# A change to a kernel

A Trainium2 kernel in raw Bass. Each change is traced through the code before it is run; then its result is given, and at the end why.

## The inputs

From the reference program:

~~~python
kernel_name = 'mk_seq_postln_d2_jaxref_r8_2f73bf'
~~~

The reference program's inputs, by name, type and shape:

~~~text
L0_attn_x: float32 [4, 1024, 128]
L0_attn_w_qkv: float32 [128, 384]
L0_attn_b_qkv: float32 [384]
L0_attn_w_proj: float32 [128, 128]
L0_attn_b_proj: float32 [128]
L0_ffn_Wr: float32 [128, 8]
L0_ffn_br: float32 [8]
L0_ffn_W1: float32 [8, 128, 512]
L0_ffn_b1: float32 [8, 512]
L0_ffn_W2: float32 [8, 512, 128]
L0_ffn_b2: float32 [8, 128]
L1_attn_Wq: float32 [128, 128]
L1_attn_bq: float32 [128]
L1_attn_Wk: float32 [128, 128]
L1_attn_bk: float32 [128]
L1_attn_Wv: float32 [128, 128]
L1_attn_bv: float32 [128]
L1_attn_Wo: float32 [128, 128]
L1_attn_bo: float32 [128]
L1_ffn_router_w: float32 [32, 128]
L1_ffn_router_bias: float32 [32]
L1_ffn_gate_w: float32 [32, 128, 128]
L1_ffn_up_w: float32 [32, 128, 128]
L1_ffn_down_w: float32 [32, 128, 128]
L1_ffn_sgate_w: float32 [512, 128]
L1_ffn_sup_w: float32 [512, 128]
L1_ffn_sdown_w: float32 [128, 512]
~~~

## The kernel

This version passes the check below. Parts that the changes do not touch are left out, as marked.

~~~python
import numpy as np
from collections import deque, namedtuple
from contextlib import ExitStack
import concourse.bass as bass
from concourse import mybir
fp32 = mybir.dt.float32
bf16 = mybir.dt.bfloat16
i32 = mybir.dt.int32
u32 = mybir.dt.uint32
ALU = mybir.AluOpType
ACT = mybir.ActivationFunctionType
AX = mybir.AxisListType
P = 128
BATCH, SEQ, C = 4, 1024, 128
N = BATCH * SEQ
TILES = N // P
TB = SEQ // P
HALF = 512
HEADS, HD = 16, 8
EPS = 1e-5
STEPS_A = 4
E0, H0, K0 = 8, 512, 2
CAP = int(np.ceil(1.2 * N / E0))
SLOTS0 = -(-CAP // P) * P
SLOT_TILES = E0 * SLOTS0 // P
# ... lines 26 to 43 left out
    def __init__(self, engine, sem, base=0):
        self.engine, self.sem, self.base, self.count = engine, sem, base, 0
# ... lines 46 to 50 left out
    def __init__(self, engine, sem, count=0):
        self.engine, self.sem, self.count = engine, sem, count
# ... lines 53 to 67 left out
class Spaced:
    def __init__(self, pool, landed):
        self.pool, self.landed, self.count = pool, landed, 0
    def start(self, **transfer):
# ... lines 72 to 74 left out
        self.pool.indirect_dma_start(oob_is_err=False, **transfer).then_inc(self.landed[u], 16)
# ... lines 76 to 84 left out
    def sb(self, name, shape, dt=fp32):
        return self.ctx.enter_context(self.nc.sbuf_tensor(name, shape, dt))
    def sem(self, name):
        taken = self.ctx.enter_context(self.nc.semaphore(name))
        self.sems.append(taken)
        return taken
# ... lines 91 to 94 left out
        M = Mem(nc, ctx)
        filled, shaped = M.sem("filled"), M.sem("shaped")
        G.spent = M.sems
# ... lines 98 to 127 left out
def emit_norm_vector(dve, G, order, i, y, stats, mv, var_eps, rstd, out_tile):
    emit_norm_moments(dve, G, order, y, stats, mv, var_eps)
    return emit_norm_scale(dve, G, i, y, mv, rstd, out_tile)
def emit_norm_moments(dve, G, order, y, stats, mv, var_eps):
    for t in range(TB - 1):
        dve.bn_stats(stats[:, t, :], y(t))
    order.done(dve.bn_stats(stats[:, TB - 1, :], y(TB - 1)))
    dve.memset(var_eps[:, 0:1], 0.0)
    for t in range(TB - 1):
        dve.bn_aggr(mv[:, t, :], stats[:, t, :])
    order.done(dve.bn_aggr(mv[:, TB - 1, :], stats[:, TB - 1, :]))
# ... lines 139 to 141 left out
    last = None
    for t in range(TB):
        last = dve.tensor_scalar(out_tile(t), y(t), mv[:, t, 0:1], rstd[:, t:t + 1],
                                 ALU.subtract, ALU.mult)
# ... lines 146 to 149 left out
def stage_linear_attention(nc, G, I, R):
# ... lines 151 to 154 left out
    with ExitStack() as ctx:
        M = Mem(nc, ctx)
        w_qkv, w_proj = M.sb("wqkv_sb", [P, 3 * C]), M.sb("wproj_sb", [P, C])
        bq, bkv, bproj = M.sb("bq_sb", [P, 1]), M.sb("bkv_sb", [P, KV]), M.sb("bproj_sb", [P, C])
        w_r, b_r = M.sb("wr_sb", [P, E0]), M.sb("br_sb", [P, E0])
# ... lines 160 to 169 left out
        stats, mv = M.sb("stats", [P, TB, 6]), M.sb("mv", [P, TB, 2])
# ... lines 171 to 188 left out
        def rounds(engine, first, back, last):
            first(0)
# ... lines 191 to 195 left out
        with nc.Block() as block:
            @block.sync
            def _(sp):
# ... lines 199 to 206 left out
                sp.dma_start(b_r[:], I["br"].to_broadcast([P, E0])).then_inc(more_weights, 16)
# ... lines 208 to 226 left out
            def _(pe):
# ... lines 228 to 258 left out
                def logits(i):
                    for t in range(TB):
                        if t % 4 == 0:
                            pe.wait_ge(xT_copied, i * 2 + t // 4 + 1)
                        mm = pe.matmul(B[7][:, t * E0:(t + 1) * E0], xT_new[:, t * P:(t + 1) * P], w_r[:],
# ... lines 264 to 294 left out
                def first(i):
# ... lines 296 to 303 left out
                rounds(pe, first, back, last)
# ... lines 305 to 357 left out
            def _(dve):
# ... lines 359 to 389 left out
                def last(i):
                    dve.wait_ge(logits_psum, i + 1)
                    dve.tensor_tensor(G.logits0[:, tiles(i), :],
                                      B[7][:, 0:TB * E0].rearrange("p (t e) -> p t e", e=E0),
                                      b_r[:, None, :].to_broadcast([P, TB, E0]), ALU.add).then_inc(logits_done, 1)
# ... lines 395 to 399 left out
                def back(i, before, more):
# ... lines 401 to 423 left out
                    for t in range(TB):
                        done = dve.bn_stats(stats[:, t, :], y[:, t, :])
# ... lines 426 to 428 left out
                    for t in range(TB):
                        done = dve.bn_aggr(mv[:, t, :], stats[:, t, :])
# ... lines 431 to 440 left out
                def first(i):
# ... lines 442 to 444 left out
                rounds(dve, first, back, last)
class Router:
    PARTS = (0, TILES - TB), (TILES - TB, TILES)
    def __init__(self, M, G, experts, chosen, name):
        self.E, self.K, self.G = experts, chosen, G
# ... lines 450 to 468 left out
def emit_softmax_topk(dve, order, R, logits, turn):
    first, last = R.PARTS[turn]
    part, each = slice(first, last), range(first, last)
    across = R.total[:, part, None].to_broadcast([P, last - first, R.E])
# ... lines 473 to 487 left out
        last = dve.tensor_tensor(R.onehot[:, k], R.G.iota_eb[:, None, 0:R.E].to_broadcast([P, TILES, R.E]),
                                 R.across(R.top_at_f[:, :, k]), ALU.is_equal)
# ... lines 490 to 510 left out
        last = dve.tensor_copy(R.by_expert[:, :, c * per:c * per + w],
                               total_bank[c][:, 0:w * R.E].rearrange("p (t e) -> p e t", e=R.E))
# ... lines 513 to 518 left out
        last = dve.tensor_tensor(R.position[:, c * per:c * per + w, :],
                                 before_bank[c][:, 0:w * R.E].rearrange("p (t e) -> p t e", e=R.E),
                                 R.by_expert[:, :, c * per:c * per + w].rearrange("p e t -> p t e"), ALU.add)
# ... lines 522 to 525 left out
def stage_route0(nc, G, I, R, W, S):
    BITS = 30
    with ExitStack() as ctx:
        M = Mem(nc, ctx)
        gate = M.sb("gate_of", [P, TILES, E0])
# ... lines 531 to 533 left out
        first_of = M.sb("first_of", [P, E0])
        count, tried, spread = M.sb("count", [P, 3]), M.sb("tried", [P, 3]), M.sb("spread", [P, E0])
# ... lines 536 to 538 left out
        above, equal, taken = [M.sb(name, [P, TILES, E0], bf16) for name in ("above", "equal", "taken")]
        limit, room = M.sb("limit", [P, E0]), M.sb("room", [P, E0])
# ... lines 541 to 543 left out
        row = M.sb("row_of", [P, K0, TILES])
        row_i, lane_i, slot_i = [M.sb(name, [P, K0, TILES], i32) for name in ("row_i", "lane_i", "slot_i")]
        lane, slot = M.sb("lane_of", [P, K0, TILES], bf16), M.sb("slot_of", [P, K0, TILES], bf16)
        in_slot = M.sb("in_slot", [P, K0, TILES, SLOT_TILES], bf16)
        in_lane = M.sb("in_lane", [P, K0, TILES, P], bf16)
        whose = M.sb("whose", [P, K0, TILES, 2, SLOT_TILES], bf16)
# ... lines 550 to 554 left out
        over = lambda v: v[:, None, :].to_broadcast([P, TILES, E0])
        with nc.Block() as block:
            @block.sync
            def _(sp):
                sp.dma_start(same_expert[:], I["c_same_expert"]).then_inc(loaded, 16)
                sp.dma_start(first_of[:], I["c_first_of"]).then_inc(loaded, 16)
                sp.dma_start(R.goes_on[:].rearrange("p e t -> p (e t)"),
                             I["c_goes_on"][:, 0:E0 * TILES].to_broadcast([P, E0 * TILES])).then_inc(loaded, 16)
# ... lines 563 to 574 left out
            def _(pe):
# ... lines 576 to 585 left out
                pe.matmul(B[1][:, 0:E0], G.ones[:], spread[:], start=True, stop=True).then_inc(limit_psum, 1)
# ... lines 587 to 591 left out
                for k in range(K0):
                    for half in range(HALVES):
                        pe.wait_ge(lanes_done, k * HALVES + half + 1)
                        for t in range(half * each, (half + 1) * each):
                            mm = pe.matmul(B[7][:, 0:2 * SLOT_TILES], in_lane[:, k, t, :],
                                           whose[:, k, t].rearrange("p x s -> p (x s)"),
                                           start=(k == 0 and t == 0), stop=(k == K0 - 1 and t == TILES - 1))
                mm.then_inc(owner_psum, 1)
            @block.vector
            def _(dve):
# ... lines 602 to 630 left out
                order.done(dve.tensor_copy(limit[:], B[1][:, 0:E0]))
# ... lines 632 to 635 left out
                order.done(dve.tensor_reduce(room[:], B[4][:, 0:R.cols].rearrange("p (t e) -> p e t", e=E0), AX.X, ALU.add))
# ... lines 637 to 641 left out
                order.done(dve.tensor_scalar(limit[:], G.iota_e[:, 0:E0], float(SLOTS0), OUT_OF_RANGE, ALU.mult, ALU.add))
# ... lines 643 to 645 left out
                for k in range(K0):
# ... lines 647 to 655 left out
                for k in range(K0):
# ... lines 657 to 665 left out
                order.done(dve.tensor_scalar(row[:], row[:], float(E0 * SLOTS0 - 1), None, ALU.min))
# ... lines 667 to 687 left out
def stage_experts0(nc, G, I, S, W):
    HC = H0 // P
    ST = SLOTS0 // P
    FIRST = min(SLOTS0, HALF)
    PARTS = ((0, FIRST), (FIRST, SLOTS0))
    RING = 3
    with ExitStack() as ctx:
        M = Mem(nc, ctx)
# ... lines 696 to 698 left out
        xT = [M.sb(f"exT_{u}", [P, SLOTS0]) for u in two]
        hT = M.sb("hT", [P, HC, SLOTS0])
# ... lines 701 to 705 left out
        with nc.Block() as block:
            @block.gpsimd
            def _(pool):
                spaced = Spaced(pool, landed)
                for e in range(E0):
                    if e >= RING:
                        pool.wait_ge(xT_psum, e - RING + 1)
                    for s in range(ST):
                        spaced.start(out=rows[e % RING][:, s, :], out_offset=None, in_=G.x_dram,
                                     in_offset=bass.IndirectOffsetOnAxis(ap=G.token0[:, e * ST + s:e * ST + s + 1], axis=0),
                                     bounds_check=N - 1)
            @block.sync
            def _(sp):
                def keep(e):
                    sp.dma_start(G.expert_out0[e * SLOTS0:(e + 1) * SLOTS0, :].rearrange("(s p) c -> p s c", p=P),
                                 y[e % 2][:]).then_inc(y_kept[e % 2], 16)
                for e in range(2, E0):
# ... lines 723 to 727 left out
                for e in range(E0 - 2, E0):
                    sp.wait_ge(y_done, e + 1)
                    keep(e)
                for u in two:
                    sp.wait_ge(y_kept[u], E0 // 2 * 16)
            @block.tensor
            def _(pe):
# ... lines 735 to 743 left out
                for e in range(E0):
# ... lines 745 to 757 left out
                    if e + 1 < E0:
# ... lines 759 to 770 left out
            def _(act):
# ... lines 772 to 777 left out
                for e in range(E0):
# ... lines 779 to 788 left out
                    if e + 1 < E0:
                        copy(e + 1)
            @block.vector
            def _(dve):
                for e in range(E0):
# ... lines 794 to 804 left out
def emit_combine_load(sp, b, got, here, expert_out, choices):
    rows, part = SEQ * choices, SEQ * choices // LOAD_PARTS
    for q in range(LOAD_PARTS):
        t = slice(q * TB // LOAD_PARTS, (q + 1) * TB // LOAD_PARTS)
        sp.dma_start(got[:, t].rearrange("p t k c -> p t (k c)"),
                     expert_out[bass.ds(b * rows + q * part, part), :]
                     .rearrange("(t p k) c -> p t (k c)", p=P, k=choices)).then_inc(here, 16)
def emit_product(engine, b, got, gate, k):
    return engine.tensor_tensor(got[:, :, k, :], got[:, :, k, :], gate[:, tiles(b), k:k + 1].to_broadcast([P, TB, C]), ALU.mult)
# ... lines 814 to 835 left out
    def next(self, by=1):
# ... lines 837 to 865 left out
def emit_load_direct(sp, G, Q, which, part):
    heads = Q.parts[which][0:GH * HD, part, :]
    rows = (G.qa, G.ka)[which][0]
    for copy in range(3):
        first = (copy * 3 * HD + part) if which == 0 else (part * 3 * HD + copy)
        sp.dma_start(rows[first:first + 3 * HD - 2:3], heads).then_inc(G.here[0], 16)
def schedule(first, more, more2):
# ... lines 873 to 878 left out
    for k in range(K):
# ... lines 880 to 884 left out
        if k == AT_OUT and not first:
# ... lines 886 to 912 left out
QKV_AT, SCALE_AT, PARTS_AT, REST_AT = 4, 1, (11, 12, 14, 15), (12, 13, 15, 16)
# ... lines 914 to 946 left out
class Chain:
    def __init__(self, M, G):
        self.G, self.bank = G, G.bank[7]
# ... lines 950 to 954 left out
        self.stats, self.mv = M.sb("side_stats", [P, TB, 6]), M.sb("side_mv", [P, TB, 2])
# ... lines 956 to 981 left out
        self.var_done, self.norm_done, self.scaled = [
            [M.sem(f"{name}_{x}") for x in "qr"] for name in ("var_done", "norm_done", "scaled")]
# ... lines 984 to 989 left out
    def x(self, b):
        return self.G.x_rows[:, tiles(b), :]
# ... lines 992 to 1009 left out
def emit_side_tensor(pe, S, Q, unit):
    kind, b, c = unit
    G, bank = S.G, S.bank_of(unit)
# ... lines 1013 to 1020 left out
    if kind == "turn_x":
        pe.wait_ge(S.scaled[0], b * TB + 4 * c + 4)
# ... lines 1023 to 1041 left out
    elif kind == "turn_new":
        pe.wait_ge(S.scaled[1], (b + 1) * TB if b == BATCH - 1 else b * TB + 4 * c + 4)
# ... lines 1044 to 1056 left out
def emit_side_scalar(act, S, Q, unit):
# ... lines 1058 to 1072 left out
    elif kind == "q":
        if b:
            act.wait_ge(Q.part_done[0], b * 3)
        act.activation(Q.full[0][:, half], S.bank_of(unit), ACT.Identity, bias=Q.b_q_scaled[:], scale=SCORE_SCALE).then_inc(S.side_read, 1)
    elif kind == "k":
        if b:
            act.wait_ge(Q.part_done[1], b * 3)
        act.activation(Q.full[1][:, half], S.bank_of(unit), ACT.Identity, bias=S.b_k[:]).then_inc(S.side_read, 1)
def emit_scale(act, S, x, b, y, first, count):
    act.wait_ge(S.norm_done[x], b + 1)
    for t in range(first, first + count):
        act.activation(S.G.x_rows[:, b * TB + t, :], y(t), ACT.Identity, bias=S.shift[x][:, t:t + 1],
                       scale=S.rstd[x][:, t:t + 1]).then_inc(S.scaled[x], 1)
def emit_part(act, S, Q, s, b, j):
# ... lines 1087 to 1092 left out
    act.activation(Q.parts[s][:, j, :], Q.full[s][:], ACT.Copy).then_inc(Q.part_done[s], 1)
def emit_rest(engine, S, Q, s, b):
    engine.wait_ge(Q.part_done[s], b * 3 + 1)
    engine.tensor_tensor(Q.full[s][:], Q.full[s][:], Q.parts[s][:, 0, :], ALU.subtract).then_inc(Q.rest_done[s], 1)
def emit_last_part(engine, S, Q, s, b):
    engine.wait_ge(Q.part_done[s], b * 3 + 2)
    engine.tensor_tensor(Q.parts[s][:, 2, :], Q.full[s][:], Q.parts[s][:, 1, :], ALU.subtract).then_inc(Q.part_done[s], 1)
def emit_exp1(act, S, b):
    act.wait_ge(S.exp_in, b + 1)
    act.activation(S.prob[:], S.prob[:], ACT.Exp).then_inc(S.exp_out, 1)
def emit_norm(pool, S, x, b):
    pool.wait_ge(S.var_done[x], b + 1)
    if b:
        pool.wait_ge(S.scaled[x], b * TB)
    pool.tensor_tensor(S.rstd[x][:], S.var_eps[x][:], S.G.minus_half[:, 0:TB], ALU.pow).then_inc(S.rstd_done[x], 1)
    pool.wait_ge(S.rstd_done[x], b + 1)
    pool.tensor_tensor(S.shift[x][:], S.less_mean[x][:], S.rstd[x][:], ALU.mult).then_inc(S.norm_done[x], 1)
def emit_bias(pool, S, b):
    S.written(pool, ("turn_x", b, 1))
    pool.tensor_tensor(S.x(b), S.x(b), S.b_o[:, None, :].to_broadcast([P, TB, C]), ALU.add).then_inc(S.biased, 1)
# ... lines 1113 to 1124 stand in the diff
                                            in1=got[:, t, 0, :] if k else x[:, t, :], op0=ALU.mult, op1=ALU.add)
# ... lines 1126 to 1138 stand in the diff
    pool.wait_ge(Q.summed, before + 1)
    pool.tensor_tensor(got[:, :, 0, :], got[:, :, 0, :], S.x(b), ALU.add).then_inc(Q.summed, 1)
    pool.wait_ge(Q.summed, before + 3)
    pool.tensor_tensor(got[:, :, 0, :], got[:, :, 0, :], got[:, :, 1, :], ALU.add).then_inc(Q.summed, 1)
def scatter_args(S, b, k, t):
    G = S.G
    return dict(out=G.sorted1, out_offset=bass.IndirectOffsetOnAxis(ap=G.to_row1[:, b * TB + t, k:k + 1], axis=0),
                in_=S.x(b)[:, t, :], in_offset=None, bounds_check=ROWS1 - 1)
def wait_rows(pool, S, b, k):
    if k == 0:
        pool.wait_ge(S.scaled[1], (b + 1) * TB)
    if k == 0 and b == BATCH // 2:
        pool.wait_ge(S.ends_cleared, E1 * 16)
    pool.wait_ge(S.rows_ready, b * K1 + k + 1)
def load_ends(nc, S, part, first, last, which):
    _, at = nc.values_load_multi_w_load_instructions(
        S.end_row[0:1, part, first:last], engines=(which,), min_val=0, max_val=E1 * REGION - P,
# ... lines 1156 to 1163 left out
def emit_scatter1(pool, S, b, k, t):
    pool.indirect_dma_start(oob_is_err=False, **scatter_args(S, b, k, t)).then_inc(S.scattered[b // 2], 16)
def measure(dve, S, order, x, b, y):
    if b:
        dve.wait_ge(S.norm_done[x], b)
    if x:
        S.read_past(dve, ("proj", b, 1))
    for t in range(TB):
        last = dve.bn_stats(S.stats[:, t, :], y(t))
        if t == TB - 1:
            order.mark(last)
        yield
    order.ready()
    yield from aggregate(dve, S, order, x, b)
def aggregate(dve, S, order, x, b):
    for t in range(TB):
        last = dve.bn_aggr(S.mv[:, t, :], S.stats[:, t, :])
# ... lines 1181 to 1227 left out
        last = dve.max(S.top[:, t, :], S.prob[:, t, :])
# ... lines 1229 to 1233 left out
        last = dve.max_index(S.top_at[:, t, :], S.top[:, t, :], S.prob[:, t, :])
# ... lines 1235 to 1242 left out
        last = dve.tensor_tensor(S.onehot[:, k], S.G.iota_eb[:, None, :].to_broadcast(wide),
                                 S.G.chosen1[:, tiles(b), k, None].to_broadcast(wide), ALU.is_equal)
# ... lines 1245 to 1249 left out
        last = dve.tensor_tensor(S.mask[:] if k == K1 - 1 else S.member[:], S.onehot[:, 0] if k == 1 else S.member[:],
                                 S.onehot[:, k], ALU.add)
# ... lines 1252 to 1278 left out
    G = S.G
# ... lines 1280 to 1302 left out
PART_TILES = 2 * SEQ * K1 // P + E1
def part_tiles(dve, S, order, part):
    tiles_now = S.tiles[:, part, 0:E1]
    first = S.start0 if part == 0 else S.start_b
    order.mark(dve.tensor_tensor(S.tiles_f[:], S.start[:], first[:], ALU.subtract))
# ... lines 1308 to 1320 left out
        order.mark(dve.scalar_tensor_tensor(out=S.start_b[:], in0=tiles_now, scalar=float(P), in1=S.start0[:],
                                            op0=ALU.mult, op1=ALU.add))
# ... lines 1323 to 1328 left out
def tile_table(dve, S, order, part):
    tiles_now, earlier = S.tiles[:, part, 0:E1], S.tiles[:, 0, :]
    table, delta = S.table[:, part, :], S.delta[:, part, :]
    first = S.start0 if part == 0 else S.start_b
# ... lines 1333 to 1353 left out
    order.mark(dve.tensor_tensor(delta, S.tiles_f[:], first[:], ALU.subtract))
# ... lines 1355 to 1366 left out
    G, wide = S.G, [P, TB * K1, E1]
# ... lines 1368 to 1388 left out
    def add(self, work):
        self.waiting.append(work)
    def advance(self, count):
        for _ in range(count):
            while self.waiting:
                if next(self.waiting[0], self) is self:
                    self.waiting.popleft()
                else:
                    break
    def drain(self):
        while self.waiting:
            self.advance(1)
class Qkv:
    def __init__(self, M, room):
        taken = 0
        def take(width):
# ... lines 1405 to 1421 stand in the diff
        Q = Qkv(M, G.w_gu)
        qa, ka, here = G.qa, G.ka, G.here
        probs = [M.sb(f"probs{b}", [P, GH, HALF]) for b in range(PRING)]
        outT = [M.sb(f"outT{c}", [P, HALF]) for c in range(2)]
        v_wide = [M.sb(f"v_wide{b}", [P, TB, GH, WIDTH]) for b in range(BUFS)]
        maxima, neg_max = M.sb("maxima", [P, 2, GH, TB]), M.sb("neg_max", [P, TB * GH])
        max_parts, max_rest = M.sb("max_parts", [TB * GH, 3, P], bf16), M.sb("max_rest", [TB * GH, P])
        recips = [M.sb(f"recip{c}", [P, 4, GH, 2]) for c in range(2)]
        max_here = [M.sem(f"max_rows_here{b}") for b in range(BUFS)]
        preset, blanked = M.sem("preset"), M.sem("v_blanked")
        scores, exps, pv = M.sem("scores"), M.sem("exps"), M.sem("pv")
        small, small_read, out_read, split = M.sem("small"), M.sem("small_read"), M.sem("out_read"), M.sem("split")
        order_sem, rows_done, neg_done = M.sem("order"), M.sem("rows_done"), M.sem("neg_done")
        PS, B = G.psum, G.bank
        Q.small_read = small_read
        SMALL, OUT = (4, 5), 6
# ... lines 1438 to 1443 left out
        with nc.Block() as block:
            @block.sync
            def _(sp):
                def keep_parts(b):
                    for j in range(3):
                        for s, store in enumerate((G.q_steps, G.k_steps)):
                            sp.wait_ge(Q.part_done[s], b * 3 + j + 1)
# ... lines 1451 to 1454 left out
                for j in range(3):
                    sp.wait_ge(Q.part_done[0], j + 1)
                    emit_load_direct(sp, G, Q, 0, j)
# ... lines 1458 to 1461 left out
                def body(s, base, odd, flags):
                    first, more, more2 = flags
                    b, quarter = divmod(s.n, QUARTERS)
                    if more2:
                        if not first:
# ... lines 1467 to 1475 left out
                    if GU_FROM <= s.n < GU_FROM + 4:
                        if s.n == GU_FROM:
                            sp.wait_ge(Q.parts_kept, BATCH * 96)
                            sp.wait_ge(S.scaled[0], BATCH * TB)
                        part = tiles(s.n - GU_FROM, E1 // 4 * 2 * H1)
                        sp.dma_start(G.w_gu[:, part], I["gu"][:, part]).then_inc(G.experts_loaded, 16)
                    if s.n == STEPS - 3:
                        sp.wait_ge(S.ends_done, 1)
                        emit_clear_ends(nc, sp, G, S, 0)
                    if s.n == STEPS - 2:
                        sp.wait_ge(pv, (STEPS - 2) * SLOTS)
                        sp.dma_start(G.w_down[:], I["down"]).then_inc(G.experts_loaded, 16)
                    if more:
                        emit_max_rows(sp, s.next())
                    if b and quarter == QUARTERS - 1:
                        keep_xT(b - 1)
                run_steps(sp, body)
                sp.wait_ge(S.xT_kept, (BATCH - 1) * 16)
# ... lines 1494 to 1501 stand in the diff
                    gather(0, t)
                pool.memset(maxima[:], -3.0e38).then_inc(preset, 1)
                for start in (S.start0, S.start):
                    pool.iota(start[:], pattern=[[REGION, E1]], base=0, channel_multiplier=0,
# ... lines 1506 to 1513 stand in the diff
                    S.read_past(pool, ("v", n // QUARTERS, 1))
                    if n >= BUFS:
                        pool.wait_ge(pv, (n - BUFS + 1) * SLOTS)
                    pool.tensor_copy(v_wide[n % BUFS][:, :, :, PAD:PAD + HD + 1],
                                     Q.v_rows[n // QUARTERS % 2][:, n % QUARTERS]).then_inc(Q.widened, 1)
                def finish(b, r, g):
                    f = FINISH[b]
                    if r == f.moments[1] + 1:
                        emit_norm(pool, S, 1, b)
                    k, t = divmod(r - f.scatter, TB)
                    if 0 <= r - f.scatter < f.paced:
                        if t == 0:
                            wait_rows(pool, S, b, k)
                        pool.wait_ge(exps, 2 * g)
                        emit_scatter1(pool, S, b, k, t)
                widen(0)
                emit_norm(pool, S, 0, 1)
                for g in range(STEPS * SLOTS):
# ... lines 1532 to 1539 left out
                    if b + 2 < BATCH and GATHER_AT <= r < GATHER_AT + TB * K0:
                        t, k = divmod(r - GATHER_AT, K0)
                        if r == GATHER_AT:
                            pool.wait_ge(S.scaled[0], (b + 2) * TB)
# ... lines 1544 to 1547 left out
                    if b + 2 < BATCH and r == NORM_AT:
                        emit_norm(pool, S, 0, b + 2)
# ... lines 1550 to 1643 left out
                            if pair is not None:
                                emit_scores(s, k, pair)
                        if k:
                            emit_pv(s, k - 1)
                        elif not flags[0]:
                            before = Step(s.n - 1, (s.buf - 1) % BUFS, 0)
                            emit_pv(before, SLOTS - 1)
                        for what in behind:
                            emit_small(base + n, (odd + n) % 2, s, what)
                            n += 1
                        if s.n * SLOTS + k in SIDE_AT:
                            emit_side_tensor(pe, S, Q, SIDE_AT[s.n * SLOTS + k])
                base = run_steps(pe, body)
                last = Step(STEPS - 1, (STEPS - 1) % BUFS, 0)
                emit_pv(last, SLOTS - 1)
                emit_small(base, base % 2, last, ("out", 0, 0))
            @block.scalar
# ... lines 1661 to 1677 stand in the diff
                        act.wait_ge(small, base_of[n])
                    act.activation(outT[n % 2][:], B[OUT], ACT.Copy).then_inc(out_read, 1)
                def beside(g):
                    b, r = divmod(g, BATCH_SLOTS)
# ... lines 1682 to 1688 stand in the diff
                    if b:
                        f = FINISH[b - 1]
                        if f.scale <= r < f.scale + TB // f.each:
                            emit_scale(act, S, 1, b - 1, lambda t: G.x_rows[:, (b - 1) * TB + t, :], f.each * (r - f.scale), f.each)
                        if r == f.exp:
                            emit_exp1(act, S, b - 1)
                def body(s, base, odd, flags):
                    for k in range(SLOTS):
                        c, j = EXP_UNITS[k]
                        q0 = max(c * HALF, j * P)
                        w = (c + 1) * HALF - q0
                        if k >= PRING or not flags[0]:
                            act.wait_ge(pv, s.n * SLOTS + k - PRING + 1)
                        for pair in range(2):
                            act.wait_ge(scores, s.n * (2 * SLOTS) + 2 * k + pair + 1)
                            act.activation(probs[k % PRING][:, 2 * pair:2 * pair + 2, 0:w],
# ... lines 1705 to 1712 left out
            def _(dve):
                order = Later(dve, S.steps)
                queue = Queue()
# ... lines 1716 to 1724 left out
                queue.add(aggregate(dve, S, order, 0, 0))
                queue.drain()
# ... lines 1727 to 1761 left out
                        qt, seg, h0, heads, width = u
                        dve.tensor_reduce(maxima[:, seg, h0:h0 + heads, qt],
                                          bank[:, 0:heads * width].rearrange("p (h k) -> p h k", h=heads),
                                          AX.X, ALU.max).then_inc(small_read, 1)
                        if u == MAX_UNITS[-2]:
                            t = s.next(ahead) if ahead else s
                            dve.wait_ge(small_read, number + 1)
                            order.done(dve.tensor_tensor(neg_max[:], maxima[:, 0].rearrange("p h t -> p (h t)"),
                                                         maxima[:, 1].rearrange("p h t -> p (h t)"), ALU.max))
                            dve.tensor_scalar(neg_max[:], neg_max[:], -1.0, None, ALU.mult).then_inc(neg_done, 1)
                            if t.n:
                                b = (t.buf - 1) % BUFS
                                dve.wait_ge(max_here[b], (t.used + (0 if t.buf else -1)) * 48 + 48)
                number = 0
                small_order = Order(dve, order_sem)
                for s, units in ((Step(0, 0, 0), MAX_UNITS), (Step(1, 1, 0), MAX_UNITS[:EARLY])):
# ... lines 1778 to 1784 stand in the diff
                queue.drain()
                def begin(b, r):
                    f = FINISH[b]
                    if r == f.moments[0]:
                        queue.add(measure(dve, S, order, 1, b, lambda t: G.x_rows[:, b * TB + t, :]))
                    if r == f.softmax[0]:
                        queue.add(soften(dve, S, order, b))
                    if r == f.choose[0]:
                        queue.add(choose(dve, S, order, b))
                    if r == f.place[0]:
                        queue.add(place(dve, S, order, b))
                    if r == f.pick[0]:
                        queue.add(pick(dve, S, order, b))
                        if b == 1:
                            queue.add(part_tiles(dve, S, order, 0))
                        if b == 2:
                            queue.add(tile_table(dve, S, order, 0))
                            for early in range(2):
                                queue.add(dense_rows(dve, S, order, early))
                def over(b, r):
                    f = FINISH[b]
                    return r in (f.moments[1], f.softmax[1], f.choose[1], f.place[1], f.pick[1])
                def body(s, base, odd, flags):
                    n = 0
                    for k, slot in enumerate(schedule(*flags)):
                        g = s.n * SLOTS + k
                        b, r = divmod(g, BATCH_SLOTS)
# ... lines 1812 to 1818 stand in the diff
                            begin(b - 2, r + BATCH_SLOTS)
                        read = g - 1 in SIDE_AT and SIDE_AT[g - 1][0] in ("v", "proj", "logits")
                        for m, what in enumerate(slot):
                            emit_small(base + n, (odd + n) % 2, s, what, small_order)
                            n += 1
                            if read and m == min(1, len(slot) - 1):
                                emit_side_vector(dve, S, Q, SIDE_AT[g - 1])
                                read = False
                            queue.advance(pace)
                        if not slot:
                            queue.advance(4)
                        if read:
                            emit_side_vector(dve, S, Q, SIDE_AT[g - 1])
                        if (b + 2 < BATCH and r == MOMENTS_AT[1] or b and over(b - 1, r)
                                or b >= 2 and over(b - 2, r + BATCH_SLOTS)):
                            queue.drain()
                base = run_steps(dve, body)
                queue.drain()
# ... lines 1837 to 1842 left out
HALF_TILES = TB // 2
class Ffn:
    def __init__(self, M, G, S):
        self.G, self.S = G, S
# ... lines 1847 to 1862 left out
SP_CLEARS_FROM, SP_CLEARS = 12, 22
ACT_CLEARS_FROM = 10
GOT_RING, AHEAD_GOT = 3, 2
# ... lines 1866 to 1871 left out
def stage_experts1(nc, G, I, S, F, out):
    with ExitStack() as ctx:
        M = Mem(nc, ctx)
# ... lines 1875 to 1880 left out
        got = [M.sb(f"f_got{v}", [P, HALF_TILES, K1, C]) for v in range(GOT_RING)]
        stats, mv = M.sb("f_stats", [P, HALF_TILES, 6]), M.sb("f_mv", [P, HALF_TILES, 2])
# ... lines 1883 to 1909 left out
        with nc.Block() as block:
            @block.sync
            def _(sp):
# ... lines 1913 to 1927 left out
                for n in range(GROUPS):
# ... lines 1929 to 1938 left out
                    first = (n - SP_CLEARS_FROM) * 2
                    if 0 <= first < SP_CLEARS:
                        if first == 0:
                            sp.wait_ge(S.ends_done, 2)
                        if first % 8 == 0:
                            ends = load_ends(nc, S, 1, first, min(first + 8, SP_CLEARS), mybir.EngineType.SP)
                        for row in ends[first % 8:first % 8 + 2]:
# ... lines 1946 to 1953 left out
            def _(pe):
                experts = {}
                def load_experts(n):
                    part, g = divmod(n, PART_GROUPS)
                    pe.wait_ge(table_read, part + 1)
                    _, values = nc.values_load_multi_w_load_instructions(
                        tile_tab[0:1, part, g * FT:(g + 2) * FT], engines=(mybir.EngineType.PE,),
                        min_val=0, max_val=E1 - 1, skip_runtime_bounds_check_because=
                        "the tables count experts up from 0 and take the minimum with E1 - 1")
# ... lines 1963 to 2058 left out
            def _(act):
# ... lines 2060 to 2087 left out
                for n in range(GROUPS):
                    if n >= 3 and n - 3 not in range(PART_GROUPS - 3, PART_GROUPS):
                        store(n - 3)
                    if n == 1:
                        emit_scale(act, S, 1, LAST, x_last, 0, TB // 2)
# ... lines 2093 to 2125 left out
            def _(dve):
                steps = Later(dve, S.steps, S.steps_so_far)
                order = Order(dve, measured)
                queue = Queue()
# ... lines 2130 to 2147 left out
                def emit_sums(i, q):
                    wait_landed(dve, got_landed, (i * HALF_TILES + 2 * q + 2) * K1)
                    for k in range(K1):
                        for t in (2 * q, 2 * q + 1):
                            at = i * HALF_TILES + t
                            last = dve.scalar_tensor_tensor(out=acc[:, at, :], in0=got[i % GOT_RING][:, t, k, :],
# ... lines 2154 to 2159 left out
                def emit_out(i):
# ... lines 2161 to 2164 left out
                    for j in range(HALF_TILES):
                        last = dve.bn_stats(stats[:, j, :], acc[:, i * HALF_TILES + j, :])
                    order.done(last)
                    for j in range(HALF_TILES):
                        last = dve.bn_aggr(mv[:, j, :], stats[:, j, :])
# ... lines 2170 to 2173 left out
                def scale_second_half():
                    dve.wait_ge(S.norm_done[1], LAST + 1)
                    for t in range(TB // 2, TB):
                        dve.tensor_scalar(x_last(t), x_last(t), S.rstd[1][:, t:t + 1], S.shift[1][:, t:t + 1],
                                          ALU.mult, ALU.add).then_inc(S.scaled[1], 1)
# ... lines 2179 to 2181 left out
                queue.add(measure(dve, S, steps, 1, LAST, x_last))
                queue.drain()
                for n in range(GROUPS):
# ... lines 2185 to 2188 left out
                    if n == EXP_AT:
                        emit_side_vector(dve, S, None, ("logits", LAST, 0))
                        queue.add(soften(dve, S, steps, LAST))
                        queue.drain()
                        queue.add(choose(dve, S, steps, LAST))
                    elif n == COUNT_AT:
                        queue.drain()
                        queue.add(place(dve, S, steps, LAST))
                        queue.drain()
                        queue.add(pick(dve, S, steps, LAST))
                        queue.add(part_tiles(dve, S, steps, 1))
                        queue.add(tile_table(dve, S, steps, 1))
                    else:
                        queue.advance(pace)
# ... lines 2203 to 2207 left out
                    if n < TABLE_AT:
                        queue.advance(pace)
                    if n == TABLE_AT:
                        queue.drain()
                        read_table(1)
                        for b in range(2, BATCH):
                            queue.add(dense_rows(dve, S, steps, b))
                    if n in SUMS_BESIDE_GROUPS:
                        emit_sums(*SUMS_BESIDE_GROUPS[n])
                queue.drain()
# ... lines 2218 to 2232 left out
            def _(pool):
                spaced, gathers = Spaced(pool, landed), Spaced(pool, got_landed)
                for i in range(FINISH[LAST - 1].paced, K1 * TB):
                    k, t = divmod(i, TB)
                    if i == FINISH[LAST - 1].paced + 4:
                        emit_norm(pool, S, 1, LAST)
# ... lines 2239 to 2245 left out
                for i in range(HALVES):
# ... lines 2247 to 2252 left out
                    for t in range(HALF_TILES):
                        for k in range(K1):
                            at = i * HALF_TILES + t
                            gathers.start(out=got[i % GOT_RING][:, t, k, :], out_offset=None, in_=G.expert_out1[i // BATCH],
                                          in_offset=bass.IndirectOffsetOnAxis(ap=G.dense1[:, at, k:k + 1], axis=0),
                                          bounds_check=PART_TILES * P - 1)
# ... lines 2259 to 2268 left out
def build(nc, I, out):
    G = Shared()
    with ExitStack() as ctx:
        M = Mem(nc, ctx)
        G.psum = ctx.enter_context(nc.psum_tensor("psum", [P, 8, HALF], fp32))
        G.bank = [G.psum[:, b, :] for b in range(8)]
        G.x_rows = M.sb("x_rows", [P, TILES, C])
        G.blank = M.sb("blank", [P, C])
        G.ident, G.ones = M.sb("ident", [P, P]), M.sb("ones_sb", [P, P])
        G.ones_b, G.before_b = M.sb("ones_b", [P, P], bf16), M.sb("before_b", [P, P], bf16)
        G.lane_b, G.tile_after_b = M.sb("lane_b", [P, P], bf16), M.sb("tile_after_b", [P, TILES], bf16)
        G.var_ready, G.rstd_ready = M.sem("var_ready"), M.sem("rstd_ready")
        G.steps, G.product_done = M.sem("steps"), M.sem("product_done")
        G.cleared = M.sem("cleared")
        G.minus_half = M.sb("minus_half", [P, TILES])
        G.q_steps = nc.dram_tensor("q_steps", [STEPS, 3, GH * HD, SEQ], bf16, kind="Internal").ap()
        G.k_steps = nc.dram_tensor("k_steps", [STEPS, 3, GH * HD, SEQ], bf16, kind="Internal").ap()
        G.xT_dram = nc.dram_tensor("xT_dram", [P, N], fp32, kind="Internal").ap()
        G.x_dram = nc.dram_tensor("x_dram", [N, C], fp32, kind="Internal").ap()
        G.sorted1 = nc.dram_tensor("sorted1", [ROWS1, C], fp32, kind="Internal").ap()
        G.expert_out1 = [nc.dram_tensor(f"expert_out1_{part}", [PART_TILES * P, C], fp32, kind="Internal").ap() for part in range(2)]
        G.expert_out0 = nc.dram_tensor("expert_out0", [E0 * SLOTS0, C], fp32, kind="Internal").ap()
        G.iota_e, G.iota_p = M.sb("iota_e", [P, E1]), M.sb("iota_p", [P, 2])
        G.iota_eb = M.sb("iota_eb", [P, E1], bf16)
        G.logits0 = M.sb("logits0", [P, TILES, E0])
        stage_setup(nc, G, I)
        G.gate0 = M.sb("gate0", [P, TILES, K0])
        G.token0, G.to_row0 = M.sb("token0", [P, SLOT_TILES], u32), M.sb("to_row0", [P, TILES, K0], u32)
        S = Chain(M, G)
        G.gate1, G.to_row1 = M.sb("gate1", [P, TILES, K1]), M.sb("to_row1", [P, TILES, K1], u32)
        G.chosen1, G.row1 = M.sb("chosen1", [P, TILES, K1], bf16), M.sb("row1", [P, TILES, K1])
        G.dense1 = M.sb("dense1", [P, TILES, K1], u32)
        G.w_gu, G.w_down, G.experts_loaded = M.sb("w_gu", [P, E1 * 2 * H1]), M.sb("w_down", [P, E1 * C]), M.sem("experts_loaded")
        G.ones_here, G.mask_rows_here = M.sem("ones_here"), M.sem("mask_rows_here")
        G.here = [M.sem(f"operands_here{b}") for b in range(BUFS)]
        with ExitStack() as operands:
# ... lines 2305 to 2309 left out
            with ExitStack() as first:
                W = Weights0(Mem(nc, first))
                with ExitStack() as choice:
                    C0 = Mem(nc, choice)
                    R = Router(C0, G, E0, K0, "r0")
# ... lines 2315 to 2319 left out
        G.acc = M.sb("acc", [P, TILES, C])
# ... lines 2321 to 2340 left out
def layouts(a):
# ... lines 2342 to 2345 left out
    return {
# ... lines 2347 to 2349 left out
        "W1": f["L0_ffn_W1"], "W2": f["L0_ffn_W2"].reshape(E0, H0 // P, P, C).transpose(0, 2, 1, 3),
        "b1": f["L0_ffn_b1"].reshape(E0, H0 // P, P).transpose(0, 2, 1), "b2": f["L0_ffn_b2"],
# ... lines 2352 to 2360 left out
        "c_same_expert": (np.arange(P)[:, None] % E0 == np.arange(P)[None, :] % E0).astype(np.float32),
        "c_first_of": (np.arange(P)[:, None] == np.arange(E0)[None, :]).astype(np.float32),
        "c_goes_on": (np.arange(E0 * TILES) % TILES > 0).astype(np.float32)[None],
# ... lines 2364 to 2372 left out
    I = {k[3:]: nc.dram_tensor(k, a.shape, mybir.dt.from_np(a.dtype), kind="ExternalInput").ap()
         for k, a in arrays.items()}
# ... lines 2375 to 2378 left out
~~~

## The check

Each version is built for the chip and then run in the instruction-level simulator with its race detector on. The run must end, and the outputs must be finite and agree with the reference within bounds. A version can fail by a data race, a semaphore race, a deadlock, NaN or inf, wrong values, a read of memory that it has not written, or a refusal by the build. The simulator fills memory that was never written with NaN and refuses most reads of bytes that still belong to an earlier tile.

## Change 1, to the kernel above

~~~diff
--- before.py
+++ after.py
@@ -1113,12 +1113,12 @@
 def emit_gather0(pool, S, Q, b, t, k):
     G = S.G
     pool.indirect_dma_start(
-        out=Q.got[:, t, k, :], out_offset=None, in_=G.expert_out0,
+        out=Q.got[b][:, t, k, :], out_offset=None, in_=G.expert_out0,
         in_offset=bass.IndirectOffsetOnAxis(ap=G.to_row0[:, b * TB + t, k:k + 1], axis=0),
-        bounds_check=E0 * SLOTS0 - 1, oob_is_err=False).then_inc(Q.got_here[t // 2], 16)
+        bounds_check=E0 * SLOTS0 - 1, oob_is_err=False).then_inc(Q.got_here[b][t // 2], 16)
 def combine_pair(dve, S, Q, order, b, q):
-    got, x = Q.got, S.x(b)
-    dve.wait_ge(Q.got_here[q], (b + 1) * 2 * K0 * 16)
+    got, x = Q.got[b], S.x(b)
+    dve.wait_ge(Q.got_here[b][q], Q.laps[b] * 2 * K0 * 16)
     for k in range(K0):
         for t in (2 * q, 2 * q + 1):
             last = dve.scalar_tensor_tensor(out=got[:, t, 0, :], in0=got[:, t, k, :], scalar=S.G.gate0[:, b * TB + t, k:k + 1],
@@ -1126,13 +1126,13 @@
         order.mark(last)
         order.ready()
     for t in (2 * q, 2 * q + 1):
-        last = dve.bn_stats(S.stats[:, t, :], Q.y(t))
+        last = dve.bn_stats(S.stats[:, t, :], Q.y(b)(t))
     order.mark(last)
     order.ready()
 def emit_combine0(pool, S, Q, b):
-    G, got = S.G, Q.got
+    G, got = S.G, Q.got[b]
     for q in range(TB // 2):
-        pool.wait_ge(Q.got_here[q], (b + 1) * 2 * K0 * 16)
+        pool.wait_ge(Q.got_here[b][q], Q.laps[b] * 2 * K0 * 16)
     for k in range(K0):
         emit_product(pool, b, got, G.gate0, k).then_inc(Q.summed, 1)
     before = (b - 1) * 4
@@ -1405,17 +1405,19 @@
             nonlocal taken
             taken += width
             return room[:, taken - width:taken]
-        self.got = take(TB * K0 * C).rearrange("p (t k c) -> p t k c", t=TB, k=K0)
+        first = take(TB * K0 * C).rearrange("p (t k c) -> p t k c", t=TB, k=K0)
+        self.got = [first, M.sb("second_got", [P, TB, K0, C]), first, first]
         self.full = [take(SEQ) for _ in range(2)]
         self.parts = [take(3 * SEQ // 2).bitcast(bf16).rearrange("p (j n) -> p j n", j=3) for _ in range(2)]
         self.v_rows = [M.sb(f"v_rows{u}", [P, HEADS // GH, TB, GH, HD + 1]) for u in range(2)]
         self.b_q_scaled = M.sb("b_q_scaled", [P, 1])
-        self.got_here, self.summed = [M.sem(f"got_here{q}") for q in range(TB // 2)], M.sem("summed")
+        first_here, second_here = [[M.sem(f"got_here{u}{q}") for q in range(TB // 2)] for u in range(2)]
+        self.got_here, self.laps, self.summed = [first_here, second_here, first_here, first_here], (1, 1, 2, 3), M.sem("summed")
         self.part_done, self.rest_done = [M.sem("q_part"), M.sem("k_part")], [M.sem("q_rest"), M.sem("k_rest")]
         self.parts_kept, self.widened, self.ones_set = M.sem("parts_kept"), M.sem("v_widened"), M.sem("v_ones")
         self.bias_scaled = M.sem("b_q_scaled_done")
-    def y(self, t):
-        return self.got[:, t, 0, :]
+    def y(self, b):
+        return lambda t: self.got[b][:, t, 0, :]
 def stage_attention(nc, G, I, S):
     with ExitStack() as ctx:
         M = Mem(nc, ctx)
@@ -1494,8 +1496,8 @@
             @block.gpsimd
             def _(pool):
                 def gather(b, t):
-                    if b and t == 0:
-                        pool.wait_ge(S.scaled[0], b * TB)
+                    if b and t:
+                        pool.wait_ge(Q.got_here[b][(t - 1) // 2], ((t - 1) % 2 + 1) * K0 * 16)
                     for k in range(K0):
                         emit_gather0(pool, S, Q, b, t, k)
                 for t in range(TB):
@@ -1506,8 +1508,9 @@
                               allow_small_or_imprecise_dtypes=True).then_inc(S.start_set, 1)
                 pool.wait_ge(blanked, BUFS)
                 pool.wait_ge(S.weights, 11 * 16)
-                emit_norm(pool, S, 0, 0)
                 for t in range(TB):
+                    if t == 1:
+                        emit_norm(pool, S, 0, 0)
                     gather(1, t)
                 emit_combine0(pool, S, Q, 1)
                 def widen(n):
@@ -1661,17 +1664,16 @@
             def _(act):
                 act.wait_ge(S.weights, 11 * 16)
                 act.wait_ge(Q.bias_scaled, 1)
-                emit_scale(act, S, 0, 0, Q.y, 0, TB)
+                emit_scale(act, S, 0, 0, Q.y(0), 0, TB)
                 for kind, c in QKV_UNITS:
                     if kind != "v":
                         emit_side_scalar(act, S, Q, (kind, 0, c))
                 for j in range(2):
                     for s in range(2):
                         emit_part(act, S, Q, s, 0, j)
+                for j in range(3):
                     act.wait_ge(Q.part_done[1], j + 1)
                     emit_load_direct(act, G, Q, 1, j)
-                act.wait_ge(Q.part_done[1], 3)
-                emit_load_direct(act, G, Q, 1, 2)
                 def emit_out(n):
                     act.wait_ge(pv, (n + 1) * SLOTS)
                     if n >= 2:
@@ -1682,7 +1684,7 @@
                     if g - 1 in SIDE_AT and SIDE_AT[g - 1][0] in ("turn_x", "q", "k", "turn_att", "turn_new"):
                         emit_side_scalar(act, S, Q, SIDE_AT[g - 1])
                     if b + 1 < BATCH and SCALE_AT <= r < SCALE_AT + 4:
-                        emit_scale(act, S, 0, b + 1, Q.y, 2 * (r - SCALE_AT), 2)
+                        emit_scale(act, S, 0, b + 1, Q.y(b + 1), 2 * (r - SCALE_AT), 2)
                     if b + 1 < BATCH and r in PARTS_AT:
                         n = PARTS_AT.index(r)
                         emit_part(act, S, Q, n % 2, b + 1, n // 2)
@@ -1778,7 +1780,7 @@
                     for u in units:
                         if number == SECOND_MOMENTS_AT:
                             dve.wait_ge(Q.summed, 4)
-                            queue.add(measure(dve, S, order, 0, 1, Q.y))
+                            queue.add(measure(dve, S, order, 0, 1, Q.y(1)))
                         emit_small(number, number % 2, s, ("max", 0, u), small_order)
                         number += 1
                         queue.advance(2)
@@ -1812,7 +1814,7 @@
                         pace = 2 if b + 1 == BATCH else 1
                         if b + 2 < BATCH and r == MOMENTS_AT[0]:
                             dve.wait_ge(Q.summed, 4 * (b + 2))
-                            queue.add(measure(dve, S, order, 0, b + 2, Q.y))
+                            queue.add(measure(dve, S, order, 0, b + 2, Q.y(b + 2)))
                         if b:
                             begin(b - 1, r)
                         if b >= 2:
~~~

### Trace

1. Hunks in order.
- `emit_gather0`, `combine_pair`, `emit_combine0`: `Q.got`, `Q.got_here` are indexed by batch, and waits use `Q.laps[b]`.
- `Qkv`: new SBUF tensor `second_got` [128, 8, 2, 128] fp32; `got` is a list of four; eight `got_here` semaphores replace four; `y(b)` returns a function.
- `gather`: the `S.scaled[0]` wait goes, and a wait on the batch's own landings comes in.
- Pool prologue: `emit_norm(pool, S, 0, 0)` moves behind `gather(1, 0)`.
- Scalar prologue: the three key loads now stand together behind all four `emit_part` calls.
- Scale and measure calls take `Q.y(b)`.

2. Buffer map. `self.got = [first, M.sb("second_got", ...), first, first]` puts batches 0, 2 and 3 in `first` and batch 1 in the new tensor. The `take` order for `first`, `full` and `parts` is unchanged, so every view into `G.w_gu` keeps its offset. Each slice `got[:, t, k, :]` is legal on a 4-D tensor, as `v_rows` is sliced likewise. Each read of `second_got` must come after 16 gathers, t = 0..7 times k = 0..1, which name all 16 blocks of 128 columns. No byte of it is left unwritten.

3. Semaphore counts. A pair q receives 2 tiles × 2 choices × 16 = 64 per batch. Batch 0 waits 1·64 on `first_here[q]`, batch 1 waits 64 on `second_here[q]`, batch 2 waits 2·64 = 128 and batch 3 waits 192, both on `first_here`. The true totals are 64, 64, 128, 192. The laps tuple `(1, 1, 2, 3)` agrees for all four.

4. Are the new intermediate waits sound, given that two DMAs in flight on one semaphore can fill each other's count? At t = 1 the wait is `got_here[1][0]` ≥ ((0 % 2) + 1)·2·16 = 32; only the two gathers of t = 0 have been issued on it, so 32 is their full sum. At t = 2 it is ≥ 64 on index 0, the sum of four. At t = 3 index 1 ≥ 32. At t = 7 index (6 // 2) = 3 ≥ 32. Each value is the whole of what was issued on that semaphore up to then, and the next tile's increment is issued after the wait. The Trainium skill says that only the full increment means landed data; here each wait asks for the full increment of everything in flight on it. These waits are met by one set of increments only.

5. The removed wait `pool.wait_ge(S.scaled[0], b * TB)` with b = 1 protected the single buffer: batch 1's gather overwrote batch 0's rows. Does anything now write a buffer still being read? Batch 1 writes `second_got`, which nobody has used in this stage. Its bytes might have belonged to an earlier stage, but `stage_experts0` drains its stores (`sp.wait_ge(y_kept[u], ...)`), and its other accesses come before that block ends; what a block's end orders is not among the printed lines, though the other tensors of this stage rely on the same hand-over.

6. Batch 2 writes `first`. The main loop has `if r == GATHER_AT: pool.wait_ge(S.scaled[0], (b + 2) * TB)`; at b = 0 that is 16, so batches 0 and 1 are scaled in full. Batch 0's readers are the DVE `scalar_tensor_tensor` and `bn_stats`, which come before `var_done`, the norm and the scales, and the scalar engine's `emit_scale`. All lie behind `scaled` ≥ 8. Batch 3 at b = 1 waits 24, covering batch 2 in `first`. The calls in lines 1544 to 1547 are left out, but this wait stands in front of them. If those lines call `gather` itself, its new wait for b ≥ 2 would be a weak one on earlier laps, which neither blocks nor is needed for the buffer.

7. Does `G.w_gu` reloading still come after all reads of `first`? Sync waits `S.scaled[0]` ≥ BATCH·TB = 32 and `Q.parts_kept`. Batch 3's final read of `first` is its scaling, so the line covers it. `second_got` lies outside `G.w_gu`.

8. Moving the norm. Pool now does: 16 gathers for batch 0, memset, iota, waits, gather(1, 0), `emit_norm(0, 0)` waiting `var_done[0]` ≥ 1, then gather(1, 1). Can this deadlock? `var_done` for batch 0 comes from the DVE path of `combine_pair` and `aggregate`, which needs only `got_here[0]` and rows already issued. The scalar engine's `emit_scale` waits `norm_done` ≥ 1, which pool gives before blocking on gather(1, 1). That wait needs only DMAs already issued. No cycle is formed. `emit_norm(pool, S, 0, 1)` still waits `scaled[0]` ≥ 8 before rewriting `rstd` and `shift`.

9. Up to 18 gathers may now be outstanding on the pool queue, against 16 before. With about 128 row descriptors each that is around 2300, and the carveout of 16 KiB per partition is far bigger. No overflow follows.

10. `emit_combine0(…, 1)`: waits of 64 on each `second_here[q]`, then two products on `got[1]` (summed 1, 2). `before` = 0, so the add waits 1, then 3, giving summed 4. DVE waits `Q.summed` ≥ 4 and then measures `Q.y(1)`, the same buffer. For batch 2, `before` = 4 and DVE waits 4·2... with b = 0, `4 * (b + 2)` = 8. That agrees. Scaling with `Q.y(b + 1)` at b = 0 reads `second_got`, at b = 1 and 2 reads `first`; every reader names its writer's buffer.

11. Scalar prologue. Formerly load j followed part j; now the four parts are issued, then waits `part_done[1]` ≥ 1, 2, 3 with a load after each. Could part 1 need a load? Part 1 depends on the rest, and `emit_rest` waits only `part_done` ≥ 1. The third piece, `emit_last_part`, waits `part_done` ≥ 2, which both copies supply. Three loads of three copies each still raise `G.here[0]`, so the total is unchanged. The parts of batch 0 are overwritten only in `PARTS_AT` and `REST_AT` slots of the main loop; the guard of `emit_part` is in left-out lines, and `keep_parts` is untouched.

12. Resources: 8·2·128·4 = 8192 more bytes per partition and four more semaphores. Totals cannot be formed, since E1, H1, BUFS and the operand tensors are left out. The single unsettled matter is therefore room.

13. Weighing. The riskiest new access is batch 1's gather, issued while batch 0 is still being combined; the separate `second_got` and separate semaphores close it, and `pool.wait_ge(S.scaled[0], (b + 2) * TB)` closes the reuse of `first`. Counts match on all laps and no wait cycle appears. The remaining risk is the build refusing for space or semaphores. The forecast is that the version passes.

Verdict before the run: it passes the check (chance of passing: 83 in 100).

### Result

The version passed the check. It also gave the right result on a Trainium2 chip.

## Why change 1 passed

A near version failed with a semaphore race:

~~~text
SemaphoreRace: Pool (I-2795) increments semaphore 198:got_here0 from 64 to 80 and is not ordered after DVE (I-9458)'s wait for it >= 64, which can be met by Pool (I-2742) (incremented it to 16), Pool (I-2745) (incremented it to 32), Pool (I-2748) (incremented it to 48), Pool (I-2751) (incremented it to 64) and also by Pool (I-2745) (incremented it to 32), Pool (I-2748) (incremented it to 48), Pool (I-2751) (incremented it to 64) and this update: on hardware the wait may pass after either.
~~~

From that version to this one:

~~~diff
--- before.py
+++ after.py
@@ -1116,8 +1116,8 @@
         out=Q.got[b][:, t, k, :], out_offset=None, in_=G.expert_out0,
         in_offset=bass.IndirectOffsetOnAxis(ap=G.to_row0[:, b * TB + t, k:k + 1], axis=0),
-        bounds_check=E0 * SLOTS0 - 1, oob_is_err=False).then_inc(Q.got_here[t // 2], 16)
+        bounds_check=E0 * SLOTS0 - 1, oob_is_err=False).then_inc(Q.got_here[b][t // 2], 16)
 def combine_pair(dve, S, Q, order, b, q):
     got, x = Q.got[b], S.x(b)
-    dve.wait_ge(Q.got_here[q], (b + 1) * 2 * K0 * 16)
+    dve.wait_ge(Q.got_here[b][q], Q.laps[b] * 2 * K0 * 16)
     for k in range(K0):
         for t in (2 * q, 2 * q + 1):
@@ -1133,5 +1133,5 @@
     G, got = S.G, Q.got[b]
     for q in range(TB // 2):
-        pool.wait_ge(Q.got_here[q], (b + 1) * 2 * K0 * 16)
+        pool.wait_ge(Q.got_here[b][q], Q.laps[b] * 2 * K0 * 16)
     for k in range(K0):
         emit_product(pool, b, got, G.gate0, k).then_inc(Q.summed, 1)
@@ -1412,5 +1412,6 @@
         self.v_rows = [M.sb(f"v_rows{u}", [P, HEADS // GH, TB, GH, HD + 1]) for u in range(2)]
         self.b_q_scaled = M.sb("b_q_scaled", [P, 1])
-        self.got_here, self.summed = [M.sem(f"got_here{q}") for q in range(TB // 2)], M.sem("summed")
+        first_here, second_here = [[M.sem(f"got_here{u}{q}") for q in range(TB // 2)] for u in range(2)]
+        self.got_here, self.laps, self.summed = [first_here, second_here, first_here, first_here], (1, 1, 2, 3), M.sem("summed")
         self.part_done, self.rest_done = [M.sem("q_part"), M.sem("k_part")], [M.sem("q_rest"), M.sem("k_rest")]
         self.parts_kept, self.widened, self.ones_set = M.sem("parts_kept"), M.sem("v_widened"), M.sem("v_ones")
@@ -1497,5 +1498,5 @@
                 def gather(b, t):
                     if b and t:
-                        pool.wait_ge(Q.got_here[(t - 1) // 2], (b * 2 + (t - 1) % 2 + 1) * K0 * 16)
+                        pool.wait_ge(Q.got_here[b][(t - 1) // 2], ((t - 1) % 2 + 1) * K0 * 16)
                     for k in range(K0):
                         emit_gather0(pool, S, Q, b, t, k)
@@ -1509,5 +1510,5 @@
                 pool.wait_ge(S.weights, 11 * 16)
                 for t in range(TB):
-                    if t == 2:
+                    if t == 1:
                         emit_norm(pool, S, 0, 0)
                     gather(1, t)
~~~

The weakest place is batch 1's first gather. The kernel before the change held it behind `pool.wait_ge(S.scaled[0], b * TB)`, so batch 0's wait for 64 had long passed when the counter rose further. The change drops that wait, and batch 1's first gathers, those of t = 0, can now start while batch 0 is still landing; those from t = 1 on come behind `emit_norm(pool, S, 0, 0)`.

The near version shows what then breaks. It had `Q.got[b]` but one `Q.got_here[t // 2]` for all batches. Pool (I-2795) raises got_here0 from 64 to 80, and nothing orders that after DVE (I-9458)'s wait for 64 or after the increments that the wait counts; the values fit batch 1's first gather. Three of batch 0's four increments plus this one also make 64. That rule is the message's, and the DMA skill page agrees: two DMAs in flight on one semaphore can let a wait pass before the earlier data has landed.

The line that keeps it right is `self.got_here, self.laps, self.summed = [first_here, second_here, first_here, first_here], (1, 1, 2, 3), ...`. Batch 1 counts on its own semaphores. Batches 2 and 3 return to `first_here` only after `pool.wait_ge(S.scaled[0], (b + 2) * TB)`, at 16 and 24, whose chain through `norm_done` and `var_done` lies behind the earlier lap's waits. For batch 1, the new waits inside `gather` ask for everything issued so far on the semaphore that they name.

The trace in hindsight. The forecast was right. Steps 3, 4 and 6 carried it: laps of 64, 64, 128 and 192, intermediate waits that ask for the full sum in flight, and the waits at 16 and 24 before `first` is reused. Step 6 argues only for the buffer; that the same wait orders the shared semaphore's next lap is not said, and step 13 names the separate semaphores without the mixed count that they prevent. Steps 5, 11 and 12 rest partly on left-out lines: the hand-over between stages, the guard in `emit_part` and the total of space. The result settles that this build has room and that the check found no fault there.

To carry over. When a wait is removed so that the next batch's DMAs start earlier, check the completion semaphore as well as the buffer: a second buffer is not enough if both batches' increments can meet one wait.
